# Interleaved layout of the stacked query/key rows, its initial fill and per-slot zero row, filler matmuls on the tensor engine, and a later schedule for weight and bias loading

A Trainium2 kernel in raw Bass, reviewed for correctness before it was run.

## The reference

~~~python
import numpy as np
import jax
import jax.numpy as jnp
def _softmax(x, axis=-1):
    return jax.nn.softmax(x, axis=axis)
def _gelu(x):
    return jax.nn.gelu(x, approximate=True)
def _silu(x):
    return jax.nn.silu(x)
def _sigmoid(x):
    return jax.nn.sigmoid(x)
def _layernorm(x, axis=-1, eps=1e-05):
    m = jnp.mean(x, axis=axis, keepdims=True)
    v = jnp.var(x, axis=axis, keepdims=True)
    return (x - m) / jnp.sqrt(v + eps)
def _scatter_add(tgt, idx, src, axis=0):
    return tgt.at[idx].add(src)
def _segment_sum(src, seg, n):
    return jax.ops.segment_sum(src, seg, n)
kernel_name = 'mk_xattn_ffn_d1_seqx_r8_6cfca1'
def setup_inputs(seed: int=0):
    np.random.seed(seed)
    _w = jnp.asarray
    def _rec_inputs():
        import jax
        import jax.numpy as jnp
        _rk = jax.random.key(seed)
        x = 7.22e-05 + 1 * jax.random.normal(jax.random.fold_in(_rk, 1), (16, 128, 256), jnp.float32)
        _lenS = 128 - jax.random.randint(jax.random.fold_in(_rk, 7), (16,), 0, max(1, 128 // 4) + 1, jnp.int32)
        _lenS2 = 128 - jax.random.randint(jax.random.fold_in(_rk, 8), (16,), 0, max(1, 128 // 4) + 1, jnp.int32)
        _ctx_2048P = jax.random.normal(jax.random.fold_in(_rk, 11), (16, 16, 256), jnp.float32)
        _ctx_2048c = jax.random.dirichlet(jax.random.fold_in(_rk, 511), 0.3 * jnp.ones((16,), jnp.float32), (16, 128))
        _ctx_2048t = jnp.einsum('bsk,bkd->bsd', _ctx_2048c, _ctx_2048P)
        _ctx_2048t = _ctx_2048t * jax.lax.rsqrt(jnp.mean(jnp.square(_ctx_2048t)) + 1e-12) * 0.953939
        ctx_2048 = 4.13588e-05 + 0.999923 * (_ctx_2048t + 0.3 * jax.random.normal(jax.random.fold_in(_rk, 611), (16, 128, 256), jnp.float32))
        return (x, ctx_2048)
    x, ctx_2048 = _rec_inputs()
    def _L0_xattn_setup():
        import jax, jax.numpy as jnp
        import numpy as np
        N_HEAD = 8
        key = jax.random.key(seed)
        k1, k2, k3 = jax.random.split(key, 3)
        B, D, L = (4, 128, 256)
        q = jax.random.normal(k1, (B, D, L), dtype=jnp.float32)
        k = jax.random.normal(k2, (B, D, L), dtype=jnp.float32)
        v = jax.random.normal(k3, (B, D, L), dtype=jnp.float32)
        gamma = jnp.ones((), dtype=jnp.float32)
        return {'q': q, 'k': k, 'v': v, 'gamma': gamma}
    _L0_xattn_all = _L0_xattn_setup()
    _L0_xattn_in = {k: v for k, v in _L0_xattn_all.items() if k in ('gamma',)}
    del _L0_xattn_all
    def _L0_ffn_setup():
        import jax, jax.numpy as jnp
        import numpy as np
        H = 256
        key = jax.random.key(seed)
        ks = jax.random.split(key, 10)
        s = 1.0 / np.sqrt(H)
        x = jax.random.normal(ks[0], (4, 256, H), dtype=jnp.float32)
        Wg = jax.random.uniform(ks[1], (2, H), jnp.float32, -s, s)
        W0a = jax.random.uniform(ks[2], (2 * H, H), jnp.float32, -s, s)
        b0a = jax.random.uniform(ks[3], (2 * H,), jnp.float32, -s, s)
        W0b = jax.random.uniform(ks[4], (H, 2 * H), jnp.float32, -s, s)
        b0b = jax.random.uniform(ks[5], (H,), jnp.float32, -s, s)
        W1a = jax.random.uniform(ks[6], (2 * H, H), jnp.float32, -s, s)
        b1a = jax.random.uniform(ks[7], (2 * H,), jnp.float32, -s, s)
        W1b = jax.random.uniform(ks[8], (H, 2 * H), jnp.float32, -s, s)
        b1b = jax.random.uniform(ks[9], (H,), jnp.float32, -s, s)
        return {'x': x, 'Wg': Wg, 'W0a': W0a, 'b0a': b0a, 'W0b': W0b, 'b0b': b0b, 'W1a': W1a, 'b1a': b1a, 'W1b': W1b, 'b1b': b1b}
    _L0_ffn_all = _L0_ffn_setup()
    _L0_ffn_in = {k: v for k, v in _L0_ffn_all.items() if k in ('Wg', 'W0a', 'b0a', 'W0b', 'b0b', 'W1a', 'b1a', 'W1b', 'b1b')}
    del _L0_ffn_all
    return {'x': x, 'ctx_2048': ctx_2048, 'L0_xattn_gamma': _L0_xattn_in['gamma'], 'L0_ffn_Wg': _L0_ffn_in['Wg'], 'L0_ffn_W0a': _L0_ffn_in['W0a'], 'L0_ffn_b0a': _L0_ffn_in['b0a'], 'L0_ffn_W0b': _L0_ffn_in['W0b'], 'L0_ffn_b0b': _L0_ffn_in['b0b'], 'L0_ffn_W1a': _L0_ffn_in['W1a'], 'L0_ffn_b1a': _L0_ffn_in['b1a'], 'L0_ffn_W1b': _L0_ffn_in['W1b'], 'L0_ffn_b1b': _L0_ffn_in['b1b']}
def reference(x, ctx_2048, L0_xattn_gamma, L0_ffn_Wg, L0_ffn_W0a, L0_ffn_b0a, L0_ffn_W0b, L0_ffn_b0b, L0_ffn_W1a, L0_ffn_b1a, L0_ffn_W1b, L0_ffn_b1b):
    import jax
    import jax.numpy as jnp
    def _L0_xattn_ref(q, k, v, gamma):
        import jax, jax.numpy as jnp
        import numpy as np
        N_HEAD = 8
        B, Dq, Lq = q.shape
        Dv, Lk = (v.shape[-2], v.shape[-1])
        h = N_HEAD
        dq = Dq // h
        dv = Dv // h
        qh = q.reshape(B, h, dq, Lq)
        kh = k.reshape(B, h, dq, Lk)
        vh = v.reshape(B, h, dv, Lk)
        scale = 1.0 / jnp.sqrt(jnp.asarray(dq, dtype=q.dtype))
        qk = jnp.einsum('bhdq,bhdl->bhql', qh, kh) * scale
        sm = jax.nn.softmax(qk, axis=-1)
        ret = jnp.einsum('bhql,bhdl->bhdq', sm, vh)
        ret = ret.reshape(B, Dv, Lq)
        return gamma * ret
    def _L0_ffn_ref(x, Wg, W0a, b0a, W0b, b0b, W1a, b1a, W1b, b1b):
        import jax, jax.numpy as jnp
        import numpy as np
        H = 256
        scores = jax.nn.softmax(jnp.einsum('bsh,eh->bse', x, Wg), axis=-1)
        top_expert = jnp.argmax(scores, axis=-1)
        h0 = jax.nn.gelu(jnp.einsum('bsh,fh->bsf', x, W0a) + b0a, approximate=False)
        out0 = jnp.einsum('bsf,hf->bsh', h0, W0b) + b0b
        h1 = jax.nn.relu(jnp.einsum('bsh,fh->bsf', x, W1a) + b1a)
        out1 = jnp.einsum('bsf,hf->bsh', h1, W1b) + b1b
        mask0 = (top_expert == 0).astype(x.dtype)[..., None]
        return out0 * mask0 + out1 * (1.0 - mask0)
    x = x + _L0_xattn_ref(_layernorm(x, axis=-1), ctx_2048, ctx_2048, L0_xattn_gamma)
    x = x + _L0_ffn_ref(_layernorm(x, axis=-1), L0_ffn_Wg, L0_ffn_W0a, L0_ffn_b0a, L0_ffn_W0b, L0_ffn_b0b, L0_ffn_W1a, L0_ffn_b1a, L0_ffn_W1b, L0_ffn_b1b)
    return x
_drawn_inputs = setup_inputs
def setup_inputs(seed=0):
    import zlib
    import numpy as np
    out = dict(_drawn_inputs(seed))
    spreads = {}
    factors = {'L0_ffn_b0a': 6.217, 'L0_ffn_b0b': 2.916, 'L0_ffn_b1a': 5.067, 'L0_ffn_b1b': 2.784}
    for name, (base, spread) in spreads.items():
        noise = np.random.default_rng([zlib.crc32(name.encode()), seed]).standard_normal(out[name].shape)
        drawn = base * np.exp(spread * noise) if base else spread * noise
        out[name] = jnp.asarray(drawn.astype(out[name].dtype))
    for name, factor in factors.items():
        out[name] = (out[name] * factor).astype(out[name].dtype)
    return out
~~~

## The kernel before

This version passed the check below.

Parts that the change does not touch are left out, as marked.

~~~python
from contextlib import ExitStack
import concourse.bass as bass
from concourse import mybir
F32 = mybir.dt.float32
F32R = mybir.dt.float32r
BF16 = mybir.dt.bfloat16
ACT = mybir.ActivationFunctionType
ALU = mybir.AluOpType
AX = mybir.AxisListType
B, C, L = 16, 128, 256
HEADS = 8
DH = C // HEADS
LC = L // 128
EXPERTS = 2
HID = 2 * L
HM = HID // 128
UNITS = EXPERTS * HM
EPS = 1e-5
SCALE = float(DH) ** -0.5
PAIRS = HEADS // 2
SLOTS = B * PAIRS
Q_PART = (1, 1, 0)
K_PART = (2, 3, 2)
STACK = DH * len(Q_PART)
ROWS = STACK + 2
LAST = B // 2 - 1
STACK_INC = 2 * len(Q_PART) * 16
LEAD = 7
AHEAD = 4
EARLY = {2: -7, 3: -2}
FIRST = 1
WIDE = range(1, 4)
QK = 3
XV = 4
X1 = 6
def build(nc, first, qkin, xvin, w1, w2, b1, b2, wg, gamma, out):
    with ExitStack() as stack:
        def sb(name, shape, dt=F32):
            return stack.enter_context(nc.sbuf_tensor(name, shape, dt))
        def pb(name, shape, dt=F32):
            return stack.enter_context(nc.psum_tensor(name, shape, dt))
        def sem(name):
            return stack.enter_context(nc.semaphore(name))
        qk = sb("qk", [128, QK, 2, L])
        parts = sb("parts", [128, 2, 4, L], F32R)
        qkst = sb("qkst", [128, 4, PAIRS, 2, L], F32R)
        qk0 = sb("qk0", [128, 2, 2, L])
        ones0 = sb("ones0", [PAIRS, 2, L])
        mv0 = sb("mv0", [128, 2, 16])
        nmax0 = sb("nmax0", [128, LC, 2, 2, 2])
        mrow0 = sb("mrow0", [HEADS, L])
        xv = sb("xv", [128, XV, 2, L])
        vt = sb("vt", [128, 2, LC * HEADS, 32])
# ... lines 54 to 58 left out
        w2l = sb("w2l", [128, UNITS, L], F32R)
        b1t = sb("b1t", [128, UNITS])
        wgb = sb("wgb", [128, EXPERTS, L])
        wgd = sb("wgd", [128, L])
        gam = sb("gam", [128, 1])
        identf = sb("identf", [128, 128])
        onesb = sb("onesb", [128, 128], BF16)
        power = sb("power", [128, 2])
        bias_f = sb("bias_f", [128, EXPERTS * L])
        bias_p = sb("bias_p", [128, 3, EXPERTS * L], BF16)
        bias_rows = sb("bias_rows", [128, EXPERTS * L], BF16)
        mv1 = sb("mv1", [128, 2, 16])
        mv2 = sb("mv2", [128, 2, 16])
# ... lines 72 to 74 left out
        P = sb("P", [128, 2, PAIRS, 2, LC, L])
# ... lines 76 to 91 left out
        st = pb("st", [128, 2, LC, L])
        od = pb("od", [128, 2 * L])
        ff = pb("ff", [128, 2, 2, 2 * C])
        tr = pb("tr", [128, 2, LC, 128])
        s_qk = [sem(f"s_qk{n}") for n in range(QK)]
        s_xv = [sem(f"s_xv{n}") for n in range(XV)]
        s_w1, s_w2, s_small = sem("s_w1"), sem("s_w2"), sem("s_small")
        s_stk = [sem(f"s_stk{n}") for n in range(4)]
        s_mst = [sem(f"s_mst{n}") for n in range(4)]
        s_st = [sem(f"s_st{n}") for n in range(2)]
        s_const, s_ones, s_kones, s_bias, s_wgd, s_vones = map(
            sem, ("s_const", "s_ones", "s_kones", "s_bias", "s_wgd", "s_vones"))
        s_stat1, s_aggr1, s_var1, s_rstd1, s_qn = map(sem, ("s_stat1", "s_aggr1", "s_var1", "s_rstd1", "s_qn"))
        s_hi, s_lo, s_k1hi, s_k1lo = map(sem, ("s_hi", "s_lo", "s_k1hi", "s_k1lo"))
        s_x0, s_c0, s_ones0, s_one0, s_m0, s_mrow0 = map(sem, ("s_x0", "s_c0", "s_ones0", "s_one0", "s_m0", "s_mrow0"))
        s_stat0, s_aggr0, s_var0, s_rstd0, s_qn0 = map(sem, ("s_stat0", "s_aggr0", "s_var0", "s_rstd0", "s_qn0"))
        s_smax, s_max, s_mT, s_mhi, s_mrow = map(sem, ("s_smax", "s_max", "s_mT", "s_mhi", "s_mrow"))
        s_sc, s_exp, s_vt, s_pv = map(sem, ("s_sc", "s_exp", "s_vt", "s_pv"))
        s_ods, s_odT, s_rden, s_attT, s_aT, s_x1 = map(
            sem, ("s_ods", "s_odT", "s_rden", "s_attT", "s_aT", "s_x1"))
        s_stat2, s_aggr2, s_var2, s_rstd2, s_xn = map(sem, ("s_stat2", "s_aggr2", "s_var2", "s_rstd2", "s_xn"))
        s_lead, s_mask = sem("s_lead"), sem("s_mask")
        s_xT, s_xTh, s_xTl, s_w1h, s_w1l = map(sem, ("s_xT", "s_xTh", "s_xTl", "s_w1h", "s_w1l"))
        s_g1, s_hid, s_g2 = sem("s_g1"), sem("s_hid"), sem("s_g2")
        s_hidHg, s_hidHr, s_hidL, s_w2h, s_w2l = map(sem, ("s_hidHg", "s_hidHr", "s_hidL", "s_w2h", "s_w2l"))
        s_lowr, s_lastH, s_lastL, s_lastg = map(sem, ("s_lowr", "s_lastH", "s_lastL", "s_lastg"))
        s_y0, s_y = sem("s_y0"), sem("s_y")
        block = stack.enter_context(nc.Block())
        def prepared(n):
            return [c for c in range(2, B) if EARLY.get(c, PAIRS * (c - AHEAD) + 1) == n]
        def place(c, places):
            return (c - 1) % places
        def turn(c, places):
            return (c - 1) // places + 1
        def second(b, e):
            return od[:, 0:L] if (b, e) == (B - 1, EXPERTS - 1) else ff[:, b % 2, e, :]
        def stack_copy(eng, c, e, r):
            qp, kp, s = Q_PART[r], K_PART[r], place(c, 4)
            eng.dma_start(qkst[64 * e + DH * r:64 * e + DH * (r + 1), s, :, :, :].bitcast(F32),
                          parts[64 * e:64 * e + 64, c % 2, qp:kp + 1:kp - qp, :].bitcast(F32)
                          ).then_inc(s_stk[s], 16)
        @block.sync
        def _(sp):
            def load_qk(c):
                if c > QK:
                    sp.wait_ge(s_lo, c - QK)
                s = place(c, QK)
                sp.dma_start(qk[:, s, :, :].rearrange("p n l -> p (n l)"), qkin[c]).then_inc(s_qk[s], 16)
            def load_xv(c):
                if c >= XV:
                    sp.wait_ge(s_x1, c - XV + 1)
                sp.dma_start(xv[:, c % XV, :, :].rearrange("p n l -> p (n l)"), xvin[c]).then_inc(s_xv[c % XV], 16)
            def stacks(c):
                if c == 2:
                    sp.wait_ge(s_kones, 4)
                if c >= 5:
                    sp.wait_ge(s_sc, PAIRS * (c - 3))
                for r in range(3):
                    sp.wait_ge((s_hi, s_lo, s_lo)[r], c)
                    for e in range(2):
                        stack_copy(sp, c, e, r)
            def max_rows(c):
                s = place(c, 4)
                for n, part in enumerate((mhigh, mlow)):
                    sp.wait_ge((s_mhi, s_mrow)[n], c)
                    sp.dma_start(qkst[STACK + n:STACK + n + 65:64, s, :, 0, :].bitcast(F32),
                                 part[:, c % 2, :].bitcast(F32)).then_inc(s_mst[s], 16)
            def store(b):
                sp.wait_ge(s_y, b + 1)
                sp.dma_start(out[b], y[:, b % 2, :]).then_inc(s_st[b % 2], 16)
            sp.dma_start(qk0[:, :, 0, :], first[0].rearrange("p (h l) -> p h l", h=2)).then_inc(s_x0, 16)
            load_qk(1)
            load_qk(2)
            sp.wait_ge(s_kones, 2)
            sp.wait_ge(s_k1hi, 1)
            sp.wait_ge(s_hi, 1)
            stack_copy(sp, 1, 0, 0)
            sp.wait_ge(s_k1lo, 1)
            stack_copy(sp, 1, 0, 1)
            sp.wait_ge(s_lo, 1)
            stack_copy(sp, 1, 0, 2)
            load_qk(3)
            sp.wait_ge(s_m0, 1)
            sp.dma_start(qk0[DH:128:32, :, 0, :], mrow0[:, :]).then_inc(s_mrow0, 16)
            load_xv(0)
            stacks(2)
            load_xv(1)
            load_qk(4)
            for b in range(B):
                if b + 5 < B:
# ... lines 182 to 192 left out
            for n in range(2):
                sp.wait_ge(s_st[n], 16 * (B // 2))
        @block.gpsimd
        def _(pool):
            def rstd(b, mv, count, s_var, s_rstd):
                pool.wait_ge(s_var, count)
                pool.tensor_tensor(mv[:, b % 2, 11:12], mv[:, b % 2, 10:11], power[:, 0:1], ALU.pow).then_inc(s_rstd, 1)
            def low(c):
                pool.wait_ge(s_hi, c)
                pool.tensor_tensor(parts[:, c % 2, 0:4:3, :], qk[:, place(c, QK), :, :], parts[:, c % 2, 1:3, :],
                                   ALU.subtract).then_inc(s_lo, 1)
            def ones_rows(half, places, count):
                pool.memset(qkst[64 * half + 32:64 * half + 64, places, :, 1, :].rearrange("p s j l -> p (s j) l").bitcast(F32),
                            1.0).then_inc(s_kones, 1)
                pool.wait_ge(s_kones, count)
            def pad_values(b):
                pool.wait_ge(s_xv[b % XV], 16 * (b // XV + 1))
                if b >= 2:
                    pool.wait_ge(s_pv, b - 1)
                pool.tensor_copy(vt[:, b % 2, :, 0:DH], xv[:, b % XV, 1, :].rearrange("p (h d) -> p h d", d=DH)).then_inc(s_vt, 1)
            def low_hidden(i, e):
                pool.wait_ge((s_hidHg, s_hidHr)[e], i + 1)
                units = slice(e * HM, (e + 1) * HM)
                pool.tensor_tensor(hidL[:, units, :], hid[:, units, :], hidH[:, units, :], ALU.subtract).then_inc(s_hidL, 1)
            def masks(b):
                pool.wait_ge(s_lead, b + 1)
                for e, op in enumerate((ALU.is_ge, ALU.is_lt)):
                    pool.tensor_scalar(mask[:, b % X1, e:e + 1], lead[:, b % X1:b % X1 + 1], 0.0, None,
                                       op).then_inc(s_mask, 1)
            pool.memset(power[:, :], -0.5).then_inc(s_const, 1)
            pool.wait_ge(s_const, 1)
            pool.memset(ones0[:, :, :], 1.0).then_inc(s_ones0, 1)
            pool.wait_ge(s_ones0, 1)
            ones_rows(0, slice(0, 1), 1)
            ones_rows(1, slice(0, 1), 2)
            pool.memset(identf[:, :], 0.0).then_inc(s_const, 1)
            pool.wait_ge(s_const, 2)
            pool.affine_select(out=identf[:, :], in_=identf[:, :], compare_op=ALU.not_equal, fill=1.0,
                               base=0, pattern=[[-1, 128]], channel_multiplier=1).then_inc(s_const, 1)
            pool.wait_ge(s_var0, 1)
            pool.tensor_tensor(mv0[:, :, 11], mv0[:, :, 10], power[:, :], ALU.pow).then_inc(s_rstd0, 1)
            pool.wait_ge(s_k1hi, 1)
            pool.tensor_tensor(parts[:, 1, 3, :], qk[:, 0, 1, :], parts[:, 1, 2, :], ALU.subtract).then_inc(s_k1lo, 1)
            rstd(1, mv1, 1, s_var1, s_rstd1)
            pool.wait_ge(s_hi, 1)
            pool.tensor_tensor(parts[:, 1, 0, :], qk[:, 0, 0, :], parts[:, 1, 1, :], ALU.subtract).then_inc(s_lo, 1)
            rstd(2, mv1, 2, s_var1, s_rstd1)
            pool.wait_ge(s_rstd1, 2)
            pool.wait_ge(s_lo, 1)
            ones_rows(0, slice(1, 4), 3)
            ones_rows(1, slice(1, 4), 4)
            pool.memset(vt[:, :, :, DH:].rearrange("p s h d -> p (s h) d"), 0.0).then_inc(s_vones, 1)
            pool.wait_ge(s_vones, 1)
            pool.memset(vt[:, :, :, DH:DH + 1].rearrange("p s h d -> p (s h) d"), 1.0).then_inc(s_vones, 1)
            pool.wait_ge(s_vones, 2)
            for n in range(-LEAD, SLOTS):
                b, j = divmod(n, PAIRS)
                for c in prepared(n):
                    if c > 2:
                        rstd(c, mv1, c, s_var1, s_rstd1)
                if j == 0 and b >= 5 and b % 2:
                    low_hidden((b - 5) // 2, 1)
                if b >= 4 and j == 3 and b % 2 == 0:
                    low_hidden((b - 4) // 2, 0)
                for c in prepared(n - 2 if n > 0 else n) if n else ():
                    low(c)
                if n == -1:
                    pad_values(0)
                if b < 0:
                    continue
                if j == 2 and b + 1 < B:
                    pad_values(b + 1)
                if j == 0 and b >= 2:
                    rstd(b - 2, mv2, b - 1, s_var2, s_rstd2)
                if j == 2 and b >= 2:
                    masks(b - 2)
                if b == 3 and j >= 2:
                    pool.wait_ge(s_w2h, j - 1)
                    half = slice((j - 2) * HM, (j - 1) * HM)
                    pool.tensor_tensor(w2l[:, half, :], w2t[:, half, :], w2h[:, half, :], ALU.subtract).then_inc(s_w2l, 1)
                if b == 3 and j < LC:
                    pool.wait_ge(s_w1h, j + 1)
# ... lines 275 to 281 left out
        def _(dve):
            def moments(b, src, mv, count, s_stat, s_aggr, s_var):
                m = mv[:, b % 2, :]
                dve.bn_stats(m[:, 0:6], src).then_inc(s_stat, 1)
                dve.wait_ge(s_stat, count)
                dve.bn_aggr(m[:, 8:10], m[:, 0:6]).then_inc(s_aggr, 1)
                dve.wait_ge(s_aggr, count)
                dve.tensor_scalar_add(m[:, 10:11], m[:, 9:10], EPS).then_inc(s_var, 1)
            def moments0():
# ... lines 291 to 302 left out
            def moments1(c):
                dve.wait_ge(s_qk[place(c, QK)], 16 * turn(c, QK))
                moments(c, qk[:, place(c, QK), 0, :], mv1, c, s_stat1, s_aggr1, s_var1)
            def q_norm(c):
                m, q = mv1[:, c % 2, :], qk[:, place(c, QK), 0, :]
                dve.wait_ge(s_rstd1, c)
                dve.tensor_scalar(q, q, m[:, 8:9], m[:, 11:12], ALU.subtract, ALU.mult).then_inc(s_qn, 1)
            def take_max0(j):
                dve.wait_ge(s_smax, j + 1)
                dve.tensor_reduce(nmax0[:, :, j % 2, :, j // 2].rearrange("p a e -> p e a"),
                                  (smax, st)[j % 2][:, :, :, :], AX.X, ALU.max, negate=True).then_inc(s_max, 1)
            def take_max(c, j):
                dve.wait_ge(s_smax, PAIRS * c + j + 1)
                if j == 0 and c >= 3:
                    dve.wait_ge(s_mT, c - 1)
                dve.tensor_reduce(nmax[:, c % 2, :, :, j].rearrange("p a e -> p e a"),
                                  (ff if c in WIDE and j % 2 else smax)[:, :, :, :], AX.X, ALU.max,
                                  negate=True).then_inc(s_max, 1)
            def max_parts(c):
                dve.wait_ge(s_mhi, c)
                if c >= 3:
                    dve.wait_ge(s_mst[place(c - 2, 4)], 32 * turn(c - 2, 4))
                dve.tensor_tensor(mlow[:, c % 2, :], tr[0:HEADS, 1, :, :].rearrange("p a t -> p (a t)"),
                                  mhigh[:, c % 2, :], ALU.subtract).then_inc(s_mrow, 1)
            def normalise(b):
                dve.wait_ge(s_odT, b + 1)
                by_head = od[:, :].rearrange("p (n d) -> p n d", d=32)
                dve.reciprocal(rden[:, :], by_head[:, :, DH]).then_inc(s_rden, 1)
                dve.wait_ge(s_rden, b + 1)
                dve.tensor_tensor(attT[:, :, :].rearrange("p a (h d) -> p (a h) d", d=DH), by_head[:, :, 0:DH],
                                  rden[:, :].unsqueeze(2).to_broadcast([128, LC * HEADS, DH]),
                                  ALU.mult).then_inc(s_attT, 1)
            def residual(b):
                dve.wait_ge(s_aT, b + 1)
                if b == 0:
                    dve.wait_ge(s_small, 64)
                dve.wait_ge(s_xv[b % XV], 16 * (b // XV + 1))
                if b >= X1:
# ... lines 341 to 353 left out
            def gate(b):
                dve.wait_ge(s_xn, b + 1)
                if b == 0:
                    dve.wait_ge(s_wgd, 1)
                dve.tensor_tensor_reduce(out=gate_prod[:, :], in0=xn[:, b % 2, :], in1=wgd[:, :], scale=1.0,
                                         scalar=0.0, op0=ALU.mult, op1=ALU.add,
                                         accum_out=lead[:, b % X1:b % X1 + 1]).then_inc(s_lead, 1)
            def low_xT(b):
                here = (slice(None), b // 2 % 2, slice(None), slice(b % 2 * C, (b % 2 + 1) * C))
                dve.wait_ge(s_xTh, b + 1)
                dve.tensor_tensor(xnTl[here], tr[:, 0, :, :], xnTh[here], ALU.subtract).then_inc(s_xTl, 1)
# ... lines 365 to 373 left out
            def split_last(m):
                units = slice(2 * m, 2 * m + 2)
                dve.wait_ge(s_hid, UNITS * LAST + 2 * m + 2)
                dve.wait_ge(s_g2, 2 * LAST)
# ... lines 378 to 380 left out
            def first_sum(b):
                t = b % 2
                dve.wait_ge(s_mask, 2 * (b + 1))
                dve.scalar_tensor_tensor(out=yt[:, t, :], in0=ff[:, t, 0, :], scalar=mask[:, b % X1, 0:1],
                                         in1=x1[:, b % X1, :], op0=ALU.mult, op1=ALU.add).then_inc(s_y0, 1)
            def second_sum(b, count):
                t = b % 2
                dve.wait_ge(s_y0, count)
                dve.wait_ge(s_st[t], 16 * (b // 2))
                dve.scalar_tensor_tensor(out=y[:, t, :], in0=second(b, 1), scalar=mask[:, b % X1, 1:2],
# ... lines 391 to 402 left out
            def gate_and_bias(step):
                if step == 0:
                    dve.wait_ge(s_small, 64)
                    dve.tensor_tensor(wgd[:, :], wgb[:, 0, :], wgb[:, 1, :], ALU.subtract).then_inc(s_wgd, 1)
                if step == 1:
                    dve.tensor_copy(bias_p[:, 0, :], bias_f[:, :]).then_inc(s_bias, 1)
                if step == 2:
                    dve.wait_ge(s_bias, 1)
                    dve.tensor_tensor(bias_f[:, :], bias_f[:, :], bias_p[:, 0, :], ALU.subtract).then_inc(s_bias, 1)
                if step == 3:
                    dve.wait_ge(s_bias, 2)
                    dve.tensor_copy(bias_p[:, 1, :], bias_f[:, :]).then_inc(s_bias, 1)
                if step == 4:
                    dve.wait_ge(s_bias, 3)
                    dve.tensor_tensor(bias_p[:, 2, :], bias_f[:, :], bias_p[:, 1, :], ALU.subtract).then_inc(s_bias, 1)
                if step == 5:
                    dve.memset(onesb[:, :], 1.0).then_inc(s_ones, 1)
                    dve.memset(bias_rows[:, :], 0.0).then_inc(s_ones, 1)
                if step == 6:
                    dve.wait_ge(s_bias, 4)
                    dve.wait_ge(s_ones, 2)
                    for n in range(3):
                        dve.tensor_copy(bias_rows[32 * n:32 * n + 1, :], bias_p[32 * n:32 * n + 1, n, :]).then_inc(s_bias, 1)
            moments0()
            moments1(1)
            q_norm0(0)
            q_norm0(1)
            q_norm(1)
            for n in range(-LEAD, SLOTS):
                b, j = divmod(n, PAIRS)
                c, k = divmod(n + LEAD, PAIRS)
                if j == 0 and b >= 6 and b % 2 == 0:
                    final(b - 5)
                if c == 0:
                    take_max0(k)
                elif c < B:
                    take_max(c, k)
                if (k == 0 and b < 4 or k == 1 and b >= 4) and 2 <= c <= B:
                    max_parts(c - 1)
                for p in prepared(n):
                    moments1(p)
                for p in prepared(n - 1):
                    q_norm(p)
                if 0 <= n < 7:
                    gate_and_bias(n)
                if j == 0 and b >= 2:
                    residual(b - 2)
                    moments2(b - 2)
                if j == 1 and b >= 2:
                    x_norm(b - 2)
                    gate(b - 2)
                if j == 3 and b >= 1:
                    normalise(b - 1)
                    if b >= 2:
# ... lines 457 to 482 left out
            first_sum(B - 2)
            second_sum(B - 2, B)
            dve.wait_ge(s_g2, B)
            second_sum(B - 1, B - 1)
        @block.scalar
        def _(act):
            def high(c):
                act.wait_ge(s_qn, c)
                if c >= 3:
                    act.wait_ge(s_stk[place(c - 2, 4)], STACK_INC * turn(c - 2, 4))
                act.activation(parts[:, c % 2, 1:3, :], qk[:, place(c, QK), :, :], ACT.Copy).then_inc(s_hi, 1)
            def exp(b, j):
                if j == 0 and b >= 2:
                    act.wait_ge(s_pv, b - 1)
                act.wait_ge(s_sc, PAIRS * b + j + 1)
                act.activation(P[:, b % 2, j, :, :, :].rearrange("p e a l -> p (e a l)"),
                               st[:, :, :, :].rearrange("p e a l -> p (e a l)"), ACT.Exp,
                               scale=SCALE).then_inc(s_exp, 1)
            def copy_max0():
                act.wait_ge(s_mT, 1)
                act.activation(mrow0[:, :], tr[0:HEADS, 1, :, :].rearrange("p a t -> p (a t)"), ACT.Copy).then_inc(s_m0, 1)
            def copy_max(c):
                if c >= 3:
                    act.wait_ge(s_mst[place(c - 2, 4)], 32 * turn(c - 2, 4))
                act.wait_ge(s_mT, c + 1)
                act.activation(mhigh[:, c % 2, :], tr[0:HEADS, 1, :, :].rearrange("p a t -> p (a t)"),
                               ACT.Copy).then_inc(s_mhi, 1)
            def copy_od(b):
                act.wait_ge(s_pv, b + 1)
                act.activation(ods[:, :, :].rearrange("p g l -> p (g l)"), od[:, :], ACT.Copy).then_inc(s_ods, 1)
            def high_xT(b):
                act.wait_ge(s_xT, b + 1)
# ... lines 515 to 521 left out
            def hidden(i, u):
# ... lines 523 to 528 left out
                act.activation(hid[:, u, :], ff[:, u // 2 % 2, u % 2, :],
                               ACT.Gelu if u < HM else ACT.Relu, bias=b1t[:, u:u + 1]).then_inc(s_hid, 1)
            act.dma_start(qk0[:, :, 1, :], first[1].rearrange("p (h l) -> p h l", h=2)).then_inc(s_c0, 16)
            act.wait_ge(s_qk[0], 16)
            act.activation(parts[:, 1, 2, :], qk[:, 0, 1, :], ACT.Copy).then_inc(s_k1hi, 1)
            act.wait_ge(s_c0, 16)
            act.wait_ge(s_ones0, 1)
            act.dma_start(qk0[DH:128:32, :, 1, :], ones0[:, :, :]).then_inc(s_one0, 16)
            act.wait_ge(s_qn, 1)
            act.activation(parts[:, 1, 1, :], qk[:, 0, 0, :], ACT.Copy).then_inc(s_hi, 1)
            act.wait_ge(s_kones, 2)
            act.wait_ge(s_k1hi, 1)
            act.wait_ge(s_hi, 1)
            stack_copy(act, 1, 1, 0)
            act.wait_ge(s_k1lo, 1)
            stack_copy(act, 1, 1, 1)
            act.wait_ge(s_lo, 1)
            stack_copy(act, 1, 1, 2)
            act.dma_start(wgb[:, :, :].rearrange("p a c -> p (a c)"), wg.partition_broadcast(128)).then_inc(s_small, 16)
            act.dma_start(gam[:, :], gamma.partition_broadcast(128)).then_inc(s_small, 16)
            act.dma_start(bias_f[:, :], b2.partition_broadcast(128)).then_inc(s_small, 16)
            act.dma_start(b1t[:, :], b1).then_inc(s_small, 16)
            for n in range(-LEAD, SLOTS):
                b, j = divmod(n, PAIRS)
                c, k = divmod(n + LEAD, PAIRS)
                if j == 1 and b >= 4:
                    if b % 2 == 0:
                        if b == 4:
                            act.wait_ge(s_small, 64)
                        for u in range(4):
                            hidden((b - 4) // 2, u)
                if b >= 1:
                    exp(b, j)
                elif 0 <= n + FIRST < PAIRS:
                    exp(0, n + FIRST)
                if n == PAIRS - 1 - LEAD:
                    copy_max0()
                if n == 0:
                    act.dma_start(w1t[:, :, :, :].rearrange("p a e f -> p (a e f)"), w1).then_inc(s_w1, 16)
                if n == PAIRS:
                    act.dma_start(w2t[:, :, :].rearrange("p u l -> p (u l)"), w2).then_inc(s_w2, 16)
                if b == 2 and j < LC:
                    act.wait_ge(s_w1, 16)
                    act.activation(w1h[:, j, :, :], w1t[:, j, :, :], ACT.Copy).then_inc(s_w1h, 1)
                if b == 3 and j < 2:
                    act.wait_ge(s_w2, 16)
                    half = slice(j * HM, (j + 1) * HM)
                    act.activation(w2h[:, half, :], w2t[:, half, :], ACT.Copy).then_inc(s_w2h, 1)
                for p in prepared(n - 2 if n > 0 else n - 1) if n else ():
                    high(p)
                if k == 0 and 2 <= c <= B:
# ... lines 580 to 592 left out
            high_xT(B - 2)
            for u in range(4, 8):
                hidden(LAST - 1, u)
            high_relu(LAST - 1)
            high_xT(B - 1)
            for u in range(UNITS):
                hidden(LAST, u)
        @block.tensor
        def _(pe):
            def maxima0(j):
                if j == 0:
                    pe.wait_ge(s_c0, 16)
                pe.wait_ge(s_qn0, j // 2 + 1)
                if j >= 2:
                    pe.wait_ge(s_max, j - 1)
                for a in range(LC):
                    for e in range(2):
                        rows = slice(64 * (j % 2) + 32 * e, 64 * (j % 2) + 32 * e + DH)
                        mm = pe.matmul((smax, st)[j % 2][:, e, a, :], qk0[rows, j // 2, 0, a * 128:(a + 1) * 128],
                                       qk0[rows, j // 2, 1, :], start=True, stop=True)
                mm.then_inc(s_smax, 1)
            def scores0(j):
                if j == 0:
                    pe.wait_ge(s_one0, 16)
                    pe.wait_ge(s_mrow0, 16)
                    pe.wait_ge(s_max, PAIRS)
                else:
                    pe.wait_ge(s_exp, j)
                for a in range(LC):
                    for e in range(2):
                        rows = slice(64 * (j % 2) + 32 * e, 64 * (j % 2) + 32 * e + DH + 1)
                        mm = pe.matmul(st[:, e, a, :], qk0[rows, j // 2, 1, a * 128:(a + 1) * 128],
                                       qk0[rows, j // 2, 0, :], start=True, stop=True)
                mm.then_inc(s_sc, 1)
            def maxima(c, j):
                s, wide = place(c, 4), c in WIDE
                if j == 0:
                    pe.wait_ge(s_stk[s], STACK_INC * turn(c, 4))
                pe.wait_ge(s_max, PAIRS * c + j - wide)
                for a in range(LC):
                    for e in range(2):
                        rows = slice(64 * e, 64 * e + STACK)
                        mm = pe.matmul((ff if wide and j % 2 else smax)[:, e, a, :], qkst[rows, s, j, 0, a * 128:(a + 1) * 128],
                                       qkst[rows, s, j, 1, :], start=True, stop=True)
                mm.then_inc(s_smax, 1)
            def scores(b, j):
                s = place(b, 4)
                if j == 0:
                    pe.wait_ge(s_mst[s], 32 * turn(b, 4))
                pe.wait_ge(s_exp, PAIRS * b + j)
                for a in range(LC):
                    for e in range(2):
                        rows = slice(64 * e, 64 * e + ROWS)
                        mm = pe.matmul(st[:, e, a, :], qkst[rows, s, j, 1, a * 128:(a + 1) * 128],
                                       qkst[rows, s, j, 0, :], start=True, stop=True)
                mm.then_inc(s_sc, 1)
            def values(b):
                pe.wait_ge(s_exp, PAIRS * (b + 1))
                pe.wait_ge(s_vt, b + 1)
                if b:
                    pe.wait_ge(s_x1, b)
                for e in range(2):
                    for a in range(LC):
                        for j in range(PAIRS):
                            mm = pe.matmul(od[32 * j:32 * j + 32, e * L:(e + 1) * L], vt[:, b % 2, HEADS * a + PAIRS * e + j, :],
                                           P[:, b % 2, j, e, a, :], start=a == 0, stop=a == LC - 1)
                mm.then_inc(s_pv, 1)
            def transpose_od(b):
                pe.wait_ge(s_ods, b + 1)
                for a in range(LC):
                    for e in range(2):
                        mm = pe.transpose(od[:, (2 * a + e) * 128:(2 * a + e + 1) * 128],
                                          ods[:, e, a * 128:(a + 1) * 128], identf[:, :])
                mm.then_inc(s_odT, 1)
            def transpose_att(b):
                pe.wait_ge(s_attT, b + 1)
                for a in range(LC):
                    mm = pe.transpose(od[:, a * 128:(a + 1) * 128], attT[:, a, :], identf[:, :])
                mm.then_inc(s_aT, 1)
            def transpose_max(c, after):
# ... lines 673 to 679 left out
                for a in range(LC):
                    rows = nmax[:, c % 2, a, :, :].rearrange("p e j -> p (e j)") if c else nmax0[:, a, :, :, :].rearrange(
                        "p j e h -> p (j e h)")
                    mm = pe.transpose(tr[0:HEADS, 1, a, :], rows, identf[:, :])
# ... lines 684 to 709 left out
            def begin(b):
                t = b % 2
                if b == 0:
                    pe.wait_ge(s_w2, 16)
                    pe.wait_ge(s_bias, 7)
                    pe.wait_ge(s_ones, 2)
                pe.wait_ge(s_hid, UNITS * (b // 2) + (UNITS if t else UNITS - 2))
                if b < B - 1:
                    pe.matmul(ff[:, t, :, :], onesb[:, :], bias_rows[:, :], start=True, stop=False)
                else:
                    pe.wait_ge(s_x1, B)
                    for e in range(EXPERTS):
                        pe.matmul(second(b, e), onesb[:, :], bias_rows[:, e * L:(e + 1) * L], start=True, stop=False)
            def high_pass(b, e):
                t = b % 2
# ... lines 725 to 733 left out
            def low_pass(b, e):
                t = b % 2
                if b // 2 == LAST - 1 and e:
                    pe.wait_ge(s_lowr, 1)
                elif b // 2 < LAST:
                    pe.wait_ge(s_hidL, EXPERTS * (b // 2) + e + 1)
                for u in range(e * HM, (e + 1) * HM):
                    if b // 2 == LAST and u % 2 == 0:
                        pe.wait_ge(s_lastL, u // 2 + 1)
                    mm = pe.matmul(second(b, e), hidL[:, u, t * C:(t + 1) * C], w2h[:, u, :],
                                   start=False, stop=u == UNITS - 1 or b == B - 1 and u == HM - 1)
                if e == EXPERTS - 1:
                    mm.then_inc(s_g2, 1)
                if e == 0 and b == B - 1:
                    mm.then_inc(s_lastg, 1)
            for n in range(-LEAD, SLOTS):
                b, j = divmod(n, PAIRS)
                c, k = divmod(n + LEAD, PAIRS)
                if b >= 1:
                    scores(b, j)
                elif 0 <= n + FIRST < PAIRS:
                    scores0(n + FIRST)
                if c == 0:
                    maxima0(k)
                elif c < B:
                    maxima(c, k)
                if n == PAIRS - 1 - LEAD:
                    pe.wait_ge(s_const, 3)
                    transpose_max(0, 0)
                if k == 0 and 2 <= c <= B:
                    transpose_max(c - 1, max(0, b - 2))
                even = b >= 4 and b % 2 == 0
                odd = b >= 5 and b % 2
                if j == 0:
                    if b >= 2:
                        transpose_att(b - 2)
                    if even:
                        for u in range(0, 4):
                            gemm1((b - 4) // 2, u)
# ... lines 773 to 775 left out
                if j == 1 and b >= 1:
                    if b == 1:
                        pe.wait_ge(s_vones, 2)
                    values(b - 1)
                if j == 2:
                    if even:
# ... lines 782 to 799 left out
            for u in range(0, 4):
                gemm1(B // 2 - 2, u)
            values(B - 1)
            transpose_x(B - 2, B)
            transpose_od(B - 1)
# ... lines 805 to 824 left out
def kernel(x, ctx_2048, L0_xattn_gamma, L0_ffn_Wg, L0_ffn_W0a, L0_ffn_b0a, L0_ffn_W0b, L0_ffn_b0b,
# ... lines 826 to 831 left out
    x = np.asarray(x)
    qk = np.stack([x, ctx], axis=2).reshape(B, 2, PAIRS, DH, 2, L).transpose(0, 1, 3, 2, 4, 5)
    first = np.zeros((2, 2, 2, 2 * DH, 2, L), x.dtype)
    first[:, :, :, 0:DH] = np.stack([x[0], ctx[0]]).reshape(2, 2, 2, 2, DH, L).transpose(0, 3, 1, 4, 2, 5)
# ... lines 836 to 850 left out
    args = [nc.dram_tensor(f"in_{n}", a.shape, F32, kind="ExternalInput").ap() for n, a in arrays.items()]
    out = nc.dram_tensor("out", (B, C, L), F32, kind="ExternalOutput").ap()
# ... lines 853 to 856 left out
~~~

## The change

The stack of high and low parts moves from three 16-row bands per half to rows interleaved with step 4. One DMA per part then reads all 128 partitions of `parts`, where two 64-partition DMAs were needed. Every fourth row is 0 on the query side and 1 on the key side, and two of those rows carry the negated maxima. The tensor engine also gets filler matmuls into the still unused `od` bank to stay busy early, and the small, weight and bias loads move later so that they do not compete with the first inputs.

~~~diff
--- before.py
+++ after.py
@@ -20,17 +20,20 @@
 PAIRS = HEADS // 2
 SLOTS = B * PAIRS
 Q_PART = (1, 1, 0)
 K_PART = (2, 3, 2)
-STACK = DH * len(Q_PART)
-ROWS = STACK + 2
+STEP = 4
+ROWS = DH * STEP
+HIGH_ROW, LOW_ROW = ROWS - 1, ROWS - 1 - STEP
+STACK = HIGH_ROW
 LAST = B // 2 - 1
-STACK_INC = 2 * len(Q_PART) * 16
 LEAD = 7
 AHEAD = 4
 EARLY = {2: -7, 3: -2}
 FIRST = 1
 WIDE = range(1, 4)
+FILL_FIRST = 14
+FILL = {-6: 3, -5: 3, -4: 6, -2: 7, -1: 4, 0: 4, 1: 4, 2: 4, 3: 6, 4: 3}
 QK = 3
 XV = 4
 X1 = 6
 def build(nc, first, qkin, xvin, w1, w2, b1, b2, wg, gamma, out):
@@ -98,10 +101,11 @@
         s_w1, s_w2, s_small = sem("s_w1"), sem("s_w2"), sem("s_small")
         s_stk = [sem(f"s_stk{n}") for n in range(4)]
         s_mst = [sem(f"s_mst{n}") for n in range(4)]
         s_st = [sem(f"s_st{n}") for n in range(2)]
-        s_const, s_ones, s_kones, s_bias, s_wgd, s_vones = map(
-            sem, ("s_const", "s_ones", "s_kones", "s_bias", "s_wgd", "s_vones"))
+        s_const, s_ones, s_zeros, s_bias, s_wgd, s_vones = map(
+            sem, ("s_const", "s_ones", "s_zeros", "s_bias", "s_wgd", "s_vones"))
+        s_fill = [sem(f"s_fill{n}") for n in range(4)]
         s_stat1, s_aggr1, s_var1, s_rstd1, s_qn = map(sem, ("s_stat1", "s_aggr1", "s_var1", "s_rstd1", "s_qn"))
         s_hi, s_lo, s_k1hi, s_k1lo = map(sem, ("s_hi", "s_lo", "s_k1hi", "s_k1lo"))
         s_x0, s_c0, s_ones0, s_one0, s_m0, s_mrow0 = map(sem, ("s_x0", "s_c0", "s_ones0", "s_one0", "s_m0", "s_mrow0"))
         s_stat0, s_aggr0, s_var0, s_rstd0, s_qn0 = map(sem, ("s_stat0", "s_aggr0", "s_var0", "s_rstd0", "s_qn0"))
@@ -115,8 +119,9 @@
         s_g1, s_hid, s_g2 = sem("s_g1"), sem("s_hid"), sem("s_g2")
         s_hidHg, s_hidHr, s_hidL, s_w2h, s_w2l = map(sem, ("s_hidHg", "s_hidHr", "s_hidL", "s_w2h", "s_w2l"))
         s_lowr, s_lastH, s_lastL, s_lastg = map(sem, ("s_lowr", "s_lastH", "s_lastL", "s_lastg"))
         s_y0, s_y = sem("s_y0"), sem("s_y")
+        s_filled = sem("s_filled")
         block = stack.enter_context(nc.Block())
         def prepared(n):
             return [c for c in range(2, B) if EARLY.get(c, PAIRS * (c - AHEAD) + 1) == n]
         def place(c, places):
@@ -124,13 +129,17 @@
         def turn(c, places):
             return (c - 1) // places + 1
         def second(b, e):
             return od[:, 0:L] if (b, e) == (B - 1, EXPERTS - 1) else ff[:, b % 2, e, :]
-        def stack_copy(eng, c, e, r):
+        def stack_copy(eng, c, r):
             qp, kp, s = Q_PART[r], K_PART[r], place(c, 4)
-            eng.dma_start(qkst[64 * e + DH * r:64 * e + DH * (r + 1), s, :, :, :].bitcast(F32),
-                          parts[64 * e:64 * e + 64, c % 2, qp:kp + 1:kp - qp, :].bitcast(F32)
-                          ).then_inc(s_stk[s], 16)
+            eng.dma_start(qkst[r:128:STEP, s, :, :, :].bitcast(F32),
+                          parts[:, c % 2, qp:kp + 1:kp - qp, :].bitcast(F32)).then_inc(s_stk[s], 16)
+        def stacked(c):
+            return 16 * (len(Q_PART) * turn(c, 4) + turn(c, 4) - 1)
+        def fill(eng, s):
+            for side in range(2):
+                eng.memset(qkst[:, s, :, side, :].bitcast(F32), float(side)).then_inc(s_fill[s], 1)
         @block.sync
         def _(sp):
             def load_qk(c):
                 if c > QK:
@@ -141,36 +150,40 @@
                 if c >= XV:
                     sp.wait_ge(s_x1, c - XV + 1)
                 sp.dma_start(xv[:, c % XV, :, :].rearrange("p n l -> p (n l)"), xvin[c]).then_inc(s_xv[c % XV], 16)
             def stacks(c):
-                if c == 2:
-                    sp.wait_ge(s_kones, 4)
-                if c >= 5:
+                s = place(c, 4)
+                if c < 5:
+                    sp.wait_ge(s_fill[s], 2)
+                else:
+                    sp.wait_ge(s_zeros, 1)
                     sp.wait_ge(s_sc, PAIRS * (c - 3))
+                    sp.dma_start(qkst[LOW_ROW:LOW_ROW + 65:64, s, :, 0, :].bitcast(F32),
+                                 mrow0[:, :]).then_inc(s_stk[s], 16)
                 for r in range(3):
                     sp.wait_ge((s_hi, s_lo, s_lo)[r], c)
-                    for e in range(2):
-                        stack_copy(sp, c, e, r)
+                    stack_copy(sp, c, r)
             def max_rows(c):
                 s = place(c, 4)
                 for n, part in enumerate((mhigh, mlow)):
+                    row = (HIGH_ROW, LOW_ROW)[n]
                     sp.wait_ge((s_mhi, s_mrow)[n], c)
-                    sp.dma_start(qkst[STACK + n:STACK + n + 65:64, s, :, 0, :].bitcast(F32),
+                    sp.dma_start(qkst[row:row + 65:64, s, :, 0, :].bitcast(F32),
                                  part[:, c % 2, :].bitcast(F32)).then_inc(s_mst[s], 16)
             def store(b):
                 sp.wait_ge(s_y, b + 1)
                 sp.dma_start(out[b], y[:, b % 2, :]).then_inc(s_st[b % 2], 16)
             sp.dma_start(qk0[:, :, 0, :], first[0].rearrange("p (h l) -> p h l", h=2)).then_inc(s_x0, 16)
             load_qk(1)
             load_qk(2)
-            sp.wait_ge(s_kones, 2)
+            sp.wait_ge(s_fill[0], 2)
             sp.wait_ge(s_k1hi, 1)
             sp.wait_ge(s_hi, 1)
-            stack_copy(sp, 1, 0, 0)
+            stack_copy(sp, 1, 0)
             sp.wait_ge(s_k1lo, 1)
-            stack_copy(sp, 1, 0, 1)
+            stack_copy(sp, 1, 1)
             sp.wait_ge(s_lo, 1)
-            stack_copy(sp, 1, 0, 2)
+            stack_copy(sp, 1, 2)
             load_qk(3)
             sp.wait_ge(s_m0, 1)
             sp.dma_start(qk0[DH:128:32, :, 0, :], mrow0[:, :]).then_inc(s_mrow0, 16)
             load_xv(0)
@@ -200,12 +213,8 @@
             def low(c):
                 pool.wait_ge(s_hi, c)
                 pool.tensor_tensor(parts[:, c % 2, 0:4:3, :], qk[:, place(c, QK), :, :], parts[:, c % 2, 1:3, :],
                                    ALU.subtract).then_inc(s_lo, 1)
-            def ones_rows(half, places, count):
-                pool.memset(qkst[64 * half + 32:64 * half + 64, places, :, 1, :].rearrange("p s j l -> p (s j) l").bitcast(F32),
-                            1.0).then_inc(s_kones, 1)
-                pool.wait_ge(s_kones, count)
             def pad_values(b):
                 pool.wait_ge(s_xv[b % XV], 16 * (b // XV + 1))
                 if b >= 2:
                     pool.wait_ge(s_pv, b - 1)
@@ -222,14 +231,17 @@
             pool.memset(power[:, :], -0.5).then_inc(s_const, 1)
             pool.wait_ge(s_const, 1)
             pool.memset(ones0[:, :, :], 1.0).then_inc(s_ones0, 1)
             pool.wait_ge(s_ones0, 1)
-            ones_rows(0, slice(0, 1), 1)
-            ones_rows(1, slice(0, 1), 2)
+            fill(pool, 0)
+            pool.wait_ge(s_fill[0], 2)
             pool.memset(identf[:, :], 0.0).then_inc(s_const, 1)
             pool.wait_ge(s_const, 2)
             pool.affine_select(out=identf[:, :], in_=identf[:, :], compare_op=ALU.not_equal, fill=1.0,
                                base=0, pattern=[[-1, 128]], channel_multiplier=1).then_inc(s_const, 1)
+            pool.wait_ge(s_const, 3)
+            fill(pool, 3)
+            pool.wait_ge(s_fill[3], 2)
             pool.wait_ge(s_var0, 1)
             pool.tensor_tensor(mv0[:, :, 11], mv0[:, :, 10], power[:, :], ALU.pow).then_inc(s_rstd0, 1)
             pool.wait_ge(s_k1hi, 1)
             pool.tensor_tensor(parts[:, 1, 3, :], qk[:, 0, 1, :], parts[:, 1, 2, :], ALU.subtract).then_inc(s_k1lo, 1)
@@ -238,10 +250,8 @@
             pool.tensor_tensor(parts[:, 1, 0, :], qk[:, 0, 0, :], parts[:, 1, 1, :], ALU.subtract).then_inc(s_lo, 1)
             rstd(2, mv1, 2, s_var1, s_rstd1)
             pool.wait_ge(s_rstd1, 2)
             pool.wait_ge(s_lo, 1)
-            ones_rows(0, slice(1, 4), 3)
-            ones_rows(1, slice(1, 4), 4)
             pool.memset(vt[:, :, :, DH:].rearrange("p s h d -> p (s h) d"), 0.0).then_inc(s_vones, 1)
             pool.wait_ge(s_vones, 1)
             pool.memset(vt[:, :, :, DH:DH + 1].rearrange("p s h d -> p (s h) d"), 1.0).then_inc(s_vones, 1)
             pool.wait_ge(s_vones, 2)
@@ -261,8 +271,11 @@
                 if b < 0:
                     continue
                 if j == 2 and b + 1 < B:
                     pad_values(b + 1)
+                if n == 0:
+                    pool.wait_ge(s_mrow0, 16)
+                    pool.memset(mrow0[:, :], 0.0).then_inc(s_zeros, 1)
                 if j == 0 and b >= 2:
                     rstd(b - 2, mv2, b - 1, s_var2, s_rstd2)
                 if j == 2 and b >= 2:
                     masks(b - 2)
@@ -414,16 +427,18 @@
                     dve.tensor_copy(bias_p[:, 1, :], bias_f[:, :]).then_inc(s_bias, 1)
                 if step == 4:
                     dve.wait_ge(s_bias, 3)
                     dve.tensor_tensor(bias_p[:, 2, :], bias_f[:, :], bias_p[:, 1, :], ALU.subtract).then_inc(s_bias, 1)
-                if step == 5:
-                    dve.memset(onesb[:, :], 1.0).then_inc(s_ones, 1)
-                    dve.memset(bias_rows[:, :], 0.0).then_inc(s_ones, 1)
                 if step == 6:
                     dve.wait_ge(s_bias, 4)
                     dve.wait_ge(s_ones, 2)
+                    dve.wait_ge(s_filled, FILL_FIRST + sum(FILL.values()))
                     for n in range(3):
                         dve.tensor_copy(bias_rows[32 * n:32 * n + 1, :], bias_p[32 * n:32 * n + 1, n, :]).then_inc(s_bias, 1)
+            fill(dve, 1)
+            fill(dve, 2)
+            dve.memset(onesb[:, :], 1.0).then_inc(s_ones, 1)
+            dve.memset(bias_rows[:, :], 0.0).then_inc(s_ones, 1)
             moments0()
             moments1(1)
             q_norm0(0)
             q_norm0(1)
@@ -442,10 +457,10 @@
                 for p in prepared(n):
                     moments1(p)
                 for p in prepared(n - 1):
                     q_norm(p)
-                if 0 <= n < 7:
-                    gate_and_bias(n)
+                if 6 <= n < 13:
+                    gate_and_bias(n - 6)
                 if j == 0 and b >= 2:
                     residual(b - 2)
                     moments2(b - 2)
                 if j == 1 and b >= 2:
@@ -488,9 +503,9 @@
         def _(act):
             def high(c):
                 act.wait_ge(s_qn, c)
                 if c >= 3:
-                    act.wait_ge(s_stk[place(c - 2, 4)], STACK_INC * turn(c - 2, 4))
+                    act.wait_ge(s_stk[place(c - 2, 4)], stacked(c - 2))
                 act.activation(parts[:, c % 2, 1:3, :], qk[:, place(c, QK), :, :], ACT.Copy).then_inc(s_hi, 1)
             def exp(b, j):
                 if j == 0 and b >= 2:
                     act.wait_ge(s_pv, b - 1)
@@ -535,20 +550,8 @@
             act.wait_ge(s_ones0, 1)
             act.dma_start(qk0[DH:128:32, :, 1, :], ones0[:, :, :]).then_inc(s_one0, 16)
             act.wait_ge(s_qn, 1)
             act.activation(parts[:, 1, 1, :], qk[:, 0, 0, :], ACT.Copy).then_inc(s_hi, 1)
-            act.wait_ge(s_kones, 2)
-            act.wait_ge(s_k1hi, 1)
-            act.wait_ge(s_hi, 1)
-            stack_copy(act, 1, 1, 0)
-            act.wait_ge(s_k1lo, 1)
-            stack_copy(act, 1, 1, 1)
-            act.wait_ge(s_lo, 1)
-            stack_copy(act, 1, 1, 2)
-            act.dma_start(wgb[:, :, :].rearrange("p a c -> p (a c)"), wg.partition_broadcast(128)).then_inc(s_small, 16)
-            act.dma_start(gam[:, :], gamma.partition_broadcast(128)).then_inc(s_small, 16)
-            act.dma_start(bias_f[:, :], b2.partition_broadcast(128)).then_inc(s_small, 16)
-            act.dma_start(b1t[:, :], b1).then_inc(s_small, 16)
             for n in range(-LEAD, SLOTS):
                 b, j = divmod(n, PAIRS)
                 c, k = divmod(n + LEAD, PAIRS)
                 if j == 1 and b >= 4:
@@ -563,10 +566,15 @@
                     exp(0, n + FIRST)
                 if n == PAIRS - 1 - LEAD:
                     copy_max0()
                 if n == 0:
+                    act.dma_start(wgb[:, :, :].rearrange("p a c -> p (a c)"), wg.partition_broadcast(128)).then_inc(s_small, 16)
+                    act.dma_start(gam[:, :], gamma.partition_broadcast(128)).then_inc(s_small, 16)
+                    act.dma_start(bias_f[:, :], b2.partition_broadcast(128)).then_inc(s_small, 16)
+                    act.dma_start(b1t[:, :], b1).then_inc(s_small, 16)
+                if n == 2:
                     act.dma_start(w1t[:, :, :, :].rearrange("p a e f -> p (a e f)"), w1).then_inc(s_w1, 16)
-                if n == PAIRS:
+                if n == 6:
                     act.dma_start(w2t[:, :, :].rearrange("p u l -> p (u l)"), w2).then_inc(s_w2, 16)
                 if b == 2 and j < LC:
                     act.wait_ge(s_w1, 16)
                     act.activation(w1h[:, j, :, :], w1t[:, j, :, :], ACT.Copy).then_inc(s_w1h, 1)
@@ -598,8 +606,11 @@
             for u in range(UNITS):
                 hidden(LAST, u)
         @block.tensor
         def _(pe):
+            def idle(count):
+                for _ in range(count):
+                    pe.matmul(od[:, :], onesb[:, :], bias_rows[:, :], start=True, stop=True).then_inc(s_filled, 1)
             def maxima0(j):
                 if j == 0:
                     pe.wait_ge(s_c0, 16)
                 pe.wait_ge(s_qn0, j // 2 + 1)
@@ -626,9 +637,9 @@
                 mm.then_inc(s_sc, 1)
             def maxima(c, j):
                 s, wide = place(c, 4), c in WIDE
                 if j == 0:
-                    pe.wait_ge(s_stk[s], STACK_INC * turn(c, 4))
+                    pe.wait_ge(s_stk[s], stacked(c))
                 pe.wait_ge(s_max, PAIRS * c + j - wide)
                 for a in range(LC):
                     for e in range(2):
                         rows = slice(64 * e, 64 * e + STACK)
@@ -745,8 +756,10 @@
                 if e == EXPERTS - 1:
                     mm.then_inc(s_g2, 1)
                 if e == 0 and b == B - 1:
                     mm.then_inc(s_lastg, 1)
+            pe.wait_ge(s_ones, 2)
+            idle(FILL_FIRST)
             for n in range(-LEAD, SLOTS):
                 b, j = divmod(n, PAIRS)
                 c, k = divmod(n + LEAD, PAIRS)
                 if b >= 1:
@@ -757,10 +770,13 @@
                     maxima0(k)
                 elif c < B:
                     maxima(c, k)
                 if n == PAIRS - 1 - LEAD:
+                    idle(FILL.get(n, 0))
                     pe.wait_ge(s_const, 3)
                     transpose_max(0, 0)
+                elif n in FILL:
+                    idle(FILL[n])
                 if k == 0 and 2 <= c <= B:
                     transpose_max(c - 1, max(0, b - 2))
                 even = b >= 4 and b % 2 == 0
                 odd = b >= 5 and b % 2
~~~

## The check

The check is the build for the chip, then a run in the instruction-level simulator with its race detector on. The run must end, and the outputs must be finite and agree with the reference within bounds. The ways it can end:

A. it passes
B. a data race: two accesses to the same memory (SBUF, PSUM or DRAM) that nothing orders, a PSUM bank conflict among them
C. a semaphore race: a wait that different increments can meet, or an increment or clear that is not ordered with a wait and can change what the wait sees
D. deadlock or hang: instructions wait on each other for ever, whether the build finds the cycle, the simulator stops, or the run times out
E. NaN or inf turns up in an output or on the way
F. wrong values: finite, but they differ from the reference by more than the check allows
G. a read of memory that was never written or still holds another tile's data, or an access out of bounds
H. the build refuses the kernel: no space, an operand or instruction that the hardware rules do not allow, or a check of the builder such as low-precision accumulation
I. the chip stops the program with an error

## The review, before the run

**Layout.** `parts` partition is 64e + 4d + j. In `stack_copy`, destination row index i = 16e + d of `qkst[r:128:STEP]` gives row 64e + 4d + r, with pair j inside the row. Flat order matches: 32·4·2·256 against 128·2·256. Rows 4d+3 stay as filled: query side 0, key side 1. `HIGH_ROW` is 63 and `LOW_ROW` is 59, both 3 mod 4, so no copy touches them. The slices `63:128:64` and `59:124:64` give rows 63/127 and 59/123, in bounds. Partition-stepped DMA destinations already existed (`qk0[DH:128:32, ...]`).

**Maxima and scores.** `maxima` reads 63 rows from base 0 or 64. That excludes row 63 but includes row 59, whose query side must be 0. For c = 1..4 the fill supplies the zero. For c ≥ 5 the DMA from `mrow0` does, 8·256 elements into 2·4·256. `scores` reads 64 rows; only rows 59 and 63 add anything, the low and high parts of the negated maximum.

**Row 59 over time.**
- The zero DMA for c waits `s_sc >= PAIRS * (c - 3)`, so `scores(c-4)` is finished, and that waited for the older `s_mst`.
- `maxima(c)` waits for the zero DMA through `stacked(c)`.
- `max_rows(c)` writes the row only after maxima, reduction, transpose, `s_mhi` and `s_mrow`.

**`mrow0` reuse.** ScalarE writes it, then `s_m0`, the SP DMA, `s_mrow0 >= 16`, the Pool memset, `s_zeros`, and SP. It is fully chained and never rewritten. Pool reaches n = 0 without needing `stacks(5)`, so there is no cycle.

**`s_stk` counts.** Turn 1 has 3 DMAs: 48. Each later turn adds 4, so turn 2 ends at 112. `stacked` gives 16·(3·1+0) = 48 and 16·(6+1) = 112. The early zero DMA of the next turn cannot disturb an older wait. It follows `scores(c-4)`, after PE's own wait in `maxima(c-4)`. Those scores also need exps that ScalarE runs after the `high` that waited. Every wait is for a whole total.

**Fill.** Slots 0 and 3 are on Pool, 1 and 2 on VectorE. Each gives two increments, and SP waits `s_fill[s] >= 2` before the first copy into each slot. The sides are disjoint. PE is ordered behind the fill through SP and `s_stk`.

**`parts` reuse.** ScalarE no longer issues copies for c = 1. `high(3)` still waits for 48 on slot 0, which follows all three copies and, through SP's waits, Pool's `s_k1lo` and `s_lo`.

**Filler matmuls.** They wait `s_ones >= 2`, and both memsets now lead the VectorE program. Output `od[:, :]` is 512 fp32, one bank. The last runs at n = 4; `values(0)`, the first real user, is at n = 5 on the same in-order engine and starts with `start=True`. No other engine touches `od` earlier. The Trainium skill's PSUM page says such a start clears the bits over bank and quadrants, so the zeros cannot leak in.

**`bias_rows` overwrite.** `FILL` sums to 44; with 14 that is 58. All keys lie in the loop range, and n = -4 is handled in its own branch, so exactly 58 increments come. Step 6 waits for 58 at n = 12, long after PE's n = 4. This closes the read-then-write hazard.

**Moved loads.** The small loads go out at n = 0. VectorE waits `s_small >= 64` at n = 6, before `gate(0)` at n = 9 and `residual(0)` at n = 8. `s_bias` reaches 7 at n = 12, before the feed-forward at b = 4. `w1` (n = 2) and `w2` (n = 6) precede their waits at n = 8 and 12.

**Race detector on interleaved rows.** The three copies are in flight together on rows r mod 4. The earlier version already had two unordered DMAs on rows {48,112} and {49,113}, so strided footprints are handled exactly.

**Least trust.** The zeroing of row 59 for c ≥ 5, and the 63-row fp32r matmul. The first closes by the chain above. The second shares its base partitions with the old 48- and 50-row forms.

Chances: A 0.88, B 0.04, C 0.01, D 0.02, E 0.005, F 0.02, G 0.005, H 0.015, I 0.005.

Forecast: A

## The result

The version passed the check. It also gave the right result on a Trainium2 chip.

## Why

The simulator run with its race detector passed, and the chip gave the right result. No run with a part left out is shown, so the slips below are reasoned from the code and were not run.

**Row layout.** `parts` partition 64e + 4d + j becomes row 64e + 4d + r, pair j, under `qkst[r:128:STEP, s, :, :, :]`. Both sides flatten in that order, with 32·4 equal to 128. Stack copies never write rows 3 mod 4, so the fill's 0 on the query side and 1 on the key side survive. Among them only `HIGH_ROW` (63) and `LOW_ROW` (59) take maxima. A maxima row on another residue would replace a query part that `scores` multiplies by a key part.

**Rows 59 and 63.** `maxima` reads `STACK` = 63 rows, so it skips row 63 and includes row 59. From c = 5 the zero DMA first waits `sp.wait_ge(s_sc, PAIRS * (c - 3))`. That puts it after `scores(c-4)`, which itself waited for the old maxima rows through `s_mst`. `maxima(c)` waits `stacked(c)`, which counts the zero DMA. Without the `s_sc` wait, the zero DMA could write row 59 while `scores(c-4)` still reads it. The three stack copies also wait for `s_hi`, which ScalarE raises for c after `exp(c-4, 3)`.

The value in row 59 is more forgiving than its ordering. A stale low part would shift every key's score for one query equally. The same shift would enter the maximum and cancel when `rden` divides by the ones column's sum. Agreement with the reference is therefore weak evidence that the row is zero. The code chain shows that better than the values do.

**`s_stk` counts.** The first use of a slot has three DMAs, 48. Each later use has four, so the second ends at 112, and `stacked` gives 48 and 112. A formula with three per turn would give 96 for the second use, which leaves 16 of its 64 increments uncovered, and those need not all belong to one DMA. The next zero DMA into a slot comes only after `scores(c-4)`, by which time PE's wait for the older total has passed.

**`mrow0` as the zero source.** ScalarE writes it, `s_m0` releases the SP copy, `s_mrow0` at 16 releases Pool's memset, and `s_zeros` releases SP. The wait `pool.wait_ge(s_mrow0, 16)` states the order against the copy directly. Pool's `low(3)` at n = -2 already stands behind that copy, because ScalarE runs `high(3)` after `exp(0, 0)`, whose `scores0(0)` waited for `s_mrow0`.

**Filler matmuls.** They write `od`, one bank of 512 fp32 columns. The last is issued at n = 4, and `values(0)` follows at n = 5 on the same in-order engine, opening with `start=a == 0`. Their results are never read.

Their inputs are set at the head of the VectorE program. PE meets `pe.wait_ge(s_ones, 2)` before its loop. Had the memsets stayed in step 5, VectorE would reach them only after `take_max0(0)`, which waits `s_smax` from PE's loop. PE would wait for VectorE's later memsets, and VectorE for PE's later matmul.

**Reuse of `bias_rows`.** `FILL` sums to 44, and with `FILL_FIRST` the total is 58. n = -4 has its own `idle` call, so all 58 increments arrive before the wait at step 6. Without that call only 52 would arrive, and VectorE would wait for ever. `take_max` at n = 12 also waits for a matmul that PE issues after the last filler. Whether that alone would satisfy the detector was not run.

**Moved loads.** `s_small` is awaited from n = 6, `s_w1` at n = 8 and `s_w2` at n = 12, each in a later trip than the one that issues its DMAs.

Nothing shown says whether the change made the kernel faster.

## On a chip

A simulator pass leaves open the real timing: the order in which the SDMA engines finish the three overlapping stack copies, and whether the fillers keep the tensor engine's clock up at all. The Trainium skill's page "DMA: Bandwidth & Descriptors" says those engines finish independently, and the code waits for whole totals; the chip run gave the right result, but no timing is shown.

## The review in hindsight

The forecast was right. The deciding steps were the count "turn 2 ends at 112", the chain for row 59 behind `s_sc`, and the filler total of 58 with n = -4 counted in its own branch.

One statement is too strong: row 59, "whose query side must be 0". A stale low part there would move the maximum and then cancel in the softmax division, since the denominator is summed from the same exponentials. The ordering of that row mattered for the race check, while a stale low part in it would have mattered little for the output; a value never written would still have been a fault. `rden`, the reciprocal of the `DH` column of `od`, shows it.

The review was right that the `s_filled` wait closes the `bias_rows` hazard. It did not mention that the `take_max` wait earlier in trip n = 12 also stands behind the fillers on PE.

## What to carry to other kernels

When a slot gains an extra DMA only from its second use on, recompute the semaphore total turn by turn and check that every waiter uses the new formula. When filler work borrows a buffer or bank, find its first real user, confirm that the user is ordered after the last filler and starts fresh, and count every increment, including those on separate branches. When setup moves to feed an early consumer, place it against the producer's own waits so that the two engines do not wait for each other. Where a stale value would cancel in the result, check its handling in the code, because agreement with a reference says little about it.
